# A change to a kernel

A Trainium2 kernel in raw Bass. Each change is traced through the code before it is run; then its result is given, and at the end why.

## The inputs

From the reference program:

~~~python
kernel_name = 'mk_gnn_resnorm_d4_gnn_r8_5d72dd'
~~~

The reference program's inputs, by name, type and shape:

~~~text
x: float32 [6250, 128]
src: int32 [106250]
dst: int32 [106250]
edge_attr_32: float32 [106250, 32]
edge_type_8: int32 [106250]
L0_gnn_coeffs_t: float32 [3]
L0_gnn_lin_weight: float32 [3, 128, 128]
L0_gnn_lin_bias: float32 [3, 128]
L0_gnn_att_src: float32 [3, 1, 4, 32]
L0_gnn_att_dst: float32 [3, 1, 4, 32]
L1_gnn_W1: float32 [160, 256]
L1_gnn_b1: float32 [256]
L1_gnn_g1: float32 [256]
L1_gnn_be1: float32 [256]
L1_gnn_W2: float32 [256, 128]
L1_gnn_b2: float32 [128]
L1_gnn_Wu: float32 [256, 128]
L1_gnn_bu: float32 [128]
L1_gnn_gu: float32 [128]
L1_gnn_beu: float32 [128]
L2_gnn_W: float32 [8, 128, 128]
L2_gnn_bias_term: float32 [8, 128]
L2_gnn_gate_weight: float32 [8, 128, 1]
L2_gnn_gate_bias: float32 [8, 1]
L2_gnn_loop_weight: float32 [128, 128]
L3_gnn_W: float32 [128, 128]
L3_gnn_att_src: float32 [1, 4, 32]
L3_gnn_att_dst: float32 [1, 4, 32]
L3_gnn_bias: float32 [128]
L3_gnn_gamma: float32 [128]
L3_gnn_beta: float32 [128]
~~~

## The kernel

This version passes the check below. Parts that the changes do not touch are left out, as marked.

~~~python
import concourse.bass as bass
from concourse import mybir
import numpy as np
from collections import namedtuple
from contextlib import ExitStack, contextmanager
F32 = mybir.dt.float32
I32 = mybir.dt.int32
ALU = mybir.AluOpType
ACT = mybir.ActivationFunctionType
AX = mybir.AxisListType
MAX_OVER_PARTITIONS = bass.bass_isa.ReduceOp.max
P = 128
F = 128
H = 4
C = F // H
HID = 2 * F
# ... lines 17 to 22 stand in the diff
ONE, AS = F, F + 1
SUMS = AS + H
EPS = 1e-5
SOFTMAX_EPS = 1e-16
SLOPE = 0.2
SPREAD = 40.0
RSQRT_SEED = 0x5F3759DF
Shapes = namedtuple("Shapes", "N E NT NP NW NG NB NBATCH BN")
Step = namedtuple("Step", "n slot visit group col base")
def shapes_of(n, e):
# ... lines 33 to 36 left out
    ng = -(-e // (GE * RING)) * RING
    return Shapes(n, e, nt, nt * P, nt * P + P, ng, nb, nt // nb, nb * P)
def wait(eng, sem, value):
    if isinstance(value, int) and value <= 0:
        return
    eng.wait_ge(sem, value)
def drive(eng, sh, stages, fast):
# ... lines 44 to 60 stand in the diff
        with eng.Fori(1, sh.NG // RING) as i:
            for k in range(RING):
                at(i * RING + k, k, i)
    for n in range(sh.NG, sh.NG + most):
        at(n, n % RING, n // RING)
class Net:
    def __init__(self, nc, ctx, sh, ins, out):
        self.nc, self.ctx, self.sh, self.ins, self.out = nc, ctx, sh, ins, out
        self.phases = 0
        def sb(name, shape, dt=F32):
            return ctx.enter_context(nc.sbuf_tensor(name, shape, dt))
        self.x = sb("x_nodes", [P, sh.NT, F])
        self.acc = sb("acc_t", [P, 2, sh.NW])
        self.h_self = self.acc[:, 1, 0:sh.NT * P].rearrange("p (t f) -> p t f", f=F)
        self.den = sb("den_t", [1 + H, sh.NW])
        self.adc = sb("adc", [P, sh.NT, 2 * H])
        self.a_self = sb("a_self", [P, sh.NT, H])
        self.ident = sb("ident", [P, P])
        self.iota_row = sb("iota_row", [P, P])
# ... lines 80 to 83 left out
        self.fast_base = sb("fast_base", [P, sh.NG])
        self.slow_base = sb("slow_base", [P, sh.NT])
        self.base_i = sb("base_i", [1, sh.NG], I32)
        self.fits = sb("fits", [1, 1], I32)
# ... lines 88 to 91 left out
        self.mlp_table = dram("mlp_table", (sh.NP, HID))
        self.rel_table = dram("rel_table", (sh.NP * R, F))
        self.rel_index = dram("rel_index", (sh.NG, P, T), I32)
@contextmanager
def phase(net, names, rings=()):
    nc = net.nc
    net.phases += 1
    tag = f"_{net.phases}"
    sems = {n: nc.alloc_semaphore(n + tag) for n in names}
    for n in rings:
        sems[n] = [nc.alloc_semaphore(f"{n}{i}{tag}") for i in range(RING)]
    handles = []
    for s in sems.values():
        handles += s if isinstance(s, list) else [s]
    with ExitStack() as ctx:
        def sb(name, shape, dt=F32):
            return ctx.enter_context(nc.sbuf_tensor(name + tag, shape, dt))
        def ps(name, shape):
            return ctx.enter_context(nc.psum_tensor(name + tag, shape, F32))
        scope = namedtuple("Scope", ["sb", "ps", "block"] + list(sems))
        with nc.Block() as block:
            yield scope(sb, ps, block, **sems)
    nc.clear_and_free_semaphores(handles)
    nc.all_engine_barrier()
def spread(ap, shape):
    return ap.broadcast_to(shape)
def tiled(ap, n, width):
# ... lines 119 to 137 stand in the diff
    dve.tensor_reduce(mean, v, AX.X, ALU.add)
    dve.drain()
    dve.tensor_scalar(mean, mean, 1.0 / F, None, ALU.mult)
    dve.drain()
    dve.tensor_tensor(v, v, tiled(mean, n, F), ALU.subtract)
    dve.drain()
    dve.tensor_tensor(square, v, v, ALU.mult)
    dve.drain()
    dve.tensor_reduce(var, square, AX.X, ALU.add)
# ... lines 147 to 153 stand in the diff
    names = ["loaded", "combined", "turned", "turned_copied", "folded", "folded_copied",
             "checked", "check_copied", "check_turned", "index_in", "index_done", "index_out",
             "flag_max", "flag_row"]
    with phase(net, names) as s:
        lw = s.sb("lin_w", [P, 3, F])
        mix = s.sb("mix", [P, 3])
# ... lines 160 to 170 left out
        dst_i = s.sb("dst_i", [P, sh.NG, T], I32)
        src_i = s.sb("src_i", [P, sh.NG, T], I32)
        typ_i = s.sb("typ_i", [P, sh.NG, T], I32)
        rel = s.sb("rel", [P, sh.NG, T])
        base_row = s.sb("base_row", [1, sh.NG])
        worst = s.sb("worst", [P, 2])
        worst_all = s.sb("worst_all", [P, 1])
        slow_i = s.sb("slow_i", [P, sh.NT], I32)
# ... lines 179 to 183 left out
        @s.block.sync
        def _(sp):
            loads = [
# ... lines 187 to 198 left out
                (net.iota_row[:, :], a["iota"].partition_broadcast(P)),
# ... lines 200 to 208 left out
            with nc.allow_non_contiguous_dma(reason="small weights, once"):
                for to, of in loads:
                    sp.dma_start(to, of).then_inc(s.loaded, 16)
# ... lines 212 to 214 left out
        @s.block.vector
        def _(dve):
            dve.wait_ge(s.loaded, 16 * LOADS)
            def mixed(out, parts):
                nc.vector.tensor_scalar(out, parts[0], mix[0:out.shape[0], 0:1], None, ALU.mult)
                for b in (1, 2):
                    dve.drain()
                    nc.vector.scalar_tensor_tensor(out, parts[b], mix[0:out.shape[0], b:b + 1], out, ALU.mult, ALU.add)
# ... lines 223 to 236 left out
            for l in range(2):
                for k in range(2):
                    nc.vector.tensor_scalar(fold[:, l, k * H:k * H + H], heads[:, :], acol[:, l, k:k + 1], None, ALU.mult)
# ... lines 240 to 249 left out
            nc.vector.scalar_tensor_tensor(src_i[:, :, :].rearrange("p g t -> p (g t)"), src_i[:, :, :].rearrange("p g t -> p (g t)"),
                                           float(R), typ_i[:, :, :].rearrange("p g t -> p (g t)"), ALU.mult, ALU.add)
# ... lines 252 to 273 left out
        def _(pool):
# ... lines 275 to 277 left out
        def _(pe):
# ... lines 279 to 286 left out
            nc.tensor.matmul(pb[:, 0:sh.NG], net.ones_row[:, :], base_row[:, :], start=True, stop=True).then_inc(s.check_copied, 1)
def gat_tables(net, layer, keep_self):
    nc, sh = net.nc, net.sh
    names = ["x_staged", "x_turned", "xt_ready", "product", "evacuated", "stored",
             "bound", "bound_all", "adc_done", "adc_stored", "zero_done", "sp_passed"]
    with phase(net, names) as s:
# ... lines 293 to 295 left out
        most = s.sb("most", [P, H])
        part = s.sb("part", [P, H])
        most_all = s.sb("most_all", [P, H])
        work = s.sb("work", [P, sh.NT, H])
# ... lines 300 to 304 left out
        @s.block.scalar
        def _(act):
            with act.Fori(0, sh.NBATCH) as i:
                wait(act, s.x_turned, i)
                nc.scalar.copy(xb[:, :, :], net.x[:, bass.ds(i * sh.NB, sh.NB), :]).then_inc(s.x_staged, 1)
# ... lines 310 to 312 left out
        @s.block.tensor
        def _(pe):
            with pe.Fori(0, sh.NBATCH) as i:
                pe.wait_ge(s.x_staged, i + 1)
                wait(pe, s.xt_ready, i)
                for t in range(sh.NB):
                    last = nc.tensor.transpose(px[:, t, :], xb[:, t, :], net.ident[:, :])
                last.then_inc(s.x_turned, 1)
                pe.wait_ge(s.xt_ready, i + 1)
                wait(pe, s.evacuated, i)
                for t in range(sh.NB):
                    nc.tensor.matmul(ph[:, t, 0:TAB + 1], xt[:, t, :], w[:, :], start=True, stop=False)
                    last = nc.tensor.matmul(ph[:, t, 0:TAB + 1], net.ones_row[:, :], row[:, :], start=False, stop=True)
                last.then_inc(s.product, 1)
        @s.block.vector
        def _(dve):
            nc.vector.memset(tab[:, :, :], 0.0)
            nc.vector.memset(most[:, :], -3.0e38)
            dve.drain()
            with dve.Fori(0, sh.NBATCH) as i:
# ... lines 333 to 335 left out
                nc.vector.tensor_copy(net.adc[:, bass.ds(i * sh.NB, sh.NB), 0:H], ph[:, 0:sh.NB, SUMS:SUMS + H])
                nc.vector.tensor_reduce(part[:, :], ph[:, 0:sh.NB, AS:AS + H].rearrange("p t h -> p h t"), AX.X, ALU.max)
                if keep_self:
                    nc.vector.tensor_copy(net.h_self[:, bass.ds(i * sh.NB, sh.NB), :], ph[:, 0:sh.NB, 0:F])
                    nc.vector.tensor_copy(net.a_self[:, bass.ds(i * sh.NB, sh.NB), :], ph[:, 0:sh.NB, AS:AS + H])
                dve.drain()
                nc.vector.tensor_tensor(most[:, :], most[:, :], part[:, :], ALU.max)
# ... lines 343 to 347 left out
            nc.vector.tensor_tensor(work[:, :, :], net.adc[:, :, 0:H], over_tiles(most_all[:, :], sh.NT, H), ALU.add)
            dve.drain()
            nc.vector.scalar_tensor_tensor(net.adc[:, :, H:2 * H], work[:, :, :], SLOPE, work[:, :, :], ALU.mult, ALU.max)
            dve.drain().then_inc(s.adc_done, 1)
        @s.block.gpsimd
        def _(pool):
# ... lines 354 to 356 left out
            nc.gpsimd.partition_all_reduce(most_all[:, :], most[:, :], P, MAX_OVER_PARTITIONS).then_inc(s.bound_all, 1)
        @s.block.sync
        def _(sp):
            with sp.Fori(0, sh.NBATCH) as i:
                sp.wait_ge(s.evacuated, i + 1)
                sp.sem_inc(s.sp_passed, 1)
                sp.dma_start(table[:, bass.ds(i * sh.NB, sh.NB), :], tab[:, :, :]).then_inc(s.stored, 16)
# ... lines 364 to 369 left out
def pick(eng, net, program):
    if net.only is not None:
        program(net.only)
        return
    fits = eng.value_load(net.fits[0:1, 0:1], min_val=0, max_val=1)
    with eng.If(fits == 1):
        program(True)
    with eng.Else():
        program(False)
def window(eng, net, st, fast):
    if not fast:
        return st.base
    return eng.value_load(net.base_i[0:1, bass.ds(st.group, 1)], min_val=0, max_val=net.sh.NP - 1)
def base_column(net, st, fast):
    table = net.fast_base if fast else net.slow_base
    return table[:, bass.ds(st.col, 1)]
def edge_pass(net, kind):
    nc, sh, a = net.nc, net.sh, net.ins
# ... lines 388 to 401 stand in the diff
            adw = s.sb("adw", [P, RING, 2 * H])
            hot_t = s.sb("hot_t", [P, 2, GE])
            iota_base = s.sb("iota_base", [P, 2])
            z = s.sb("z", [P, 2, T * H])
            z2 = s.sb("z2", [P, 2, T * H])
            sums = s.sb("sums", [P, 2, SUMS])
            p_adc = [s.ps(f"p_adc{k}", [P, T, 64]) for k in range(2)]
# ... lines 409 to 421 stand in the diff
            p_sum = [s.ps(f"p_sum{k}", [P, 512]) for k in range(2)]
        table = net.gat_table if gat else net.mlp_table if mlp else net.rel_table
        indices = net.rel_index if rel else a["src_cols"]
        def depth(fast, k):
            return k if fast else 1
        @s.block.sync
        def _(sp):
            def load(st, fast):
                ring = depth(fast, RING)
                wait(sp, s.onehot, st.n - ring + 1)
                if gat:
                    wait(sp, s.turned_onehot, st.n - ring + 1)
                    wait(sp, s.adc_gathered, st.n - ring + 1)
                if mlp:
                    wait(sp, s.summed, st.n - ring + 1)
                wait(sp, s.gathered[st.slot], st.visit * 16 * T)
                sp.sem_inc(s.sp_passed, 1)
                sp.dma_start(idx[:, st.slot, :], indices[bass.ds(st.group, 1), :, :].rearrange("g p t -> p (g t)")).then_inc(s.index_in[st.slot], 16)
                sp.dma_start(dsts[:, st.slot, :], a["dst_cols"][bass.ds(st.group, 1), :, :].rearrange("g p t -> p (g t)")).then_inc(s.operands_in[st.slot], 16)
                if gat:
                    first = window(sp, net, st, fast)
# ... lines 443 to 454 stand in the diff
            def gather(st, fast):
                pool.wait_ge(s.index_in[st.slot], (st.visit + 1) * 16)
                wait(pool, s.summed, st.n - depth(fast, RING) + 1)
                pool.sem_inc(s.pool_passed, 1)
                for t in range(T):
                    pool.indirect_dma_start(
# ... lines 461 to 476 stand in the diff
                    dve.drain()
                    nc.vector.tensor_scalar(hot_t[:, k, :], drow[:, st.slot, :], iota_base[:, k:k + 1], None, ALU.is_equal).then_inc(s.turned_onehot, 1)
            def logits(st, fast):
                k = st.slot % 2
                dve.wait_ge(s.adc_gathered, st.n + 1)
                dve.wait_ge(s.gathered[st.slot], (st.visit + 1) * 16 * T)
                wait(dve, s.weights_ready, st.n - depth(fast, 2) + 1)
                zk = z[:, k, :].rearrange("p (t h) -> p t h", h=H)
                z2k = z2[:, k, :].rearrange("p (t h) -> p t h", h=H)
                nc.vector.tensor_tensor(zk, rows[:, st.slot, :, AS:AS + H], p_adc[k][:, :, 0:H], ALU.add)
                dve.drain()
                nc.vector.scalar_tensor_tensor(z2[:, k, :], z[:, k, :], SLOPE, z[:, k, :], ALU.mult, ALU.max)
                dve.drain()
                nc.vector.tensor_tensor(zk, z2k, p_adc[k][:, :, H:2 * H], ALU.subtract)
                dve.drain()
                nc.vector.tensor_scalar(z[:, k, :], z[:, k, :], 0.0, None, ALU.min).then_inc(s.logits, 1)
            def weigh(st, fast):
                dve.wait_ge(s.weights_ready, st.n + 1)
# ... lines 495 to 516 stand in the diff
                k = st.slot % 2
                first = window(dve, net, st, fast)
                if gat:
                    dve.wait_ge(s.sums_turned, st.n + 1)
                    part, dpart = net.acc[:, 0, bass.ds(first, P)], net.den[:, bass.ds(first, P)]
                    nc.vector.tensor_tensor(part, part, p_turn[k][:, 0:P], ALU.add)
                    nc.vector.tensor_tensor(dpart, dpart, p_turn[k][0:1 + H, P:2 * P], ALU.add)
                elif mlp:
                    dve.wait_ge(s.summed, st.n + 1)
                    part = net.acc[:, :, bass.ds(first, P)]
                    nc.vector.tensor_tensor(part, part, p_sum[k][:, :, :], ALU.add)
                else:
                    dve.wait_ge(s.summed, st.n + 1)
                    part = net.acc[:, 0, bass.ds(first, P)]
# ... lines 531 to 557 stand in the diff
        def _(act):
            def weights(st, fast):
                k = st.slot % 2
                act.wait_ge(s.logits, st.n + 1)
                nc.scalar.activation(rows[:, st.slot, :, AS:AS + H], z[:, k, :].rearrange("p (t h) -> p t h", h=H), ACT.Exp).then_inc(s.weights_ready, 1)
            def copy_sums(st, fast):
                k = st.slot % 2
                act.wait_ge(s.summed, st.n + 1)
                wait(act, s.sums_turned, st.n - depth(fast, 2) + 1)
# ... lines 567 to 576 stand in the diff
                act.wait_ge(s.scaled, st.n + 1)
# ... lines 578 to 588 stand in the diff
        @s.block.tensor
        def _(pe):
            def spread_adc(st, fast):
                k = st.slot % 2
                pe.wait_ge(s.turned_onehot, st.n + 1)
                pe.wait_ge(s.operands_in[st.slot], (st.visit + 1) * operands)
                wait(pe, s.logits, st.n - depth(fast, 2) + 1)
                for t in range(T):
                    last = nc.tensor.matmul(p_adc[k][:, t, 0:2 * H], hot_t[:, k, t * P:(t + 1) * P], adw[:, st.slot, :], start=True, stop=True)
                last.then_inc(s.adc_gathered, 1)
# ... lines 599 to 608 stand in the diff
                if gat:
                    pe.wait_ge(s.messages, st.n + 1)
                    wait(pe, s.sums_copied, st.n - depth(fast, 2) + 1)
                    for t in range(T):
                        last = nc.tensor.matmul(p_sum[k][:, 0:SUMS], hot[:, st.slot, t, :], rows[:, st.slot, t, 0:SUMS], start=(t == 0), stop=(t == T - 1))
                elif mlp:
                    pe.wait_ge(s.hidden, st.n + 1)
                    wait(pe, s.added, st.n - depth(fast, 2) + 1)
                    for b in range(2):
                        for t in range(T):
                            last = nc.tensor.matmul(p_sum[k][:, b, :], rows[:, st.slot, t, b * F:(b + 1) * F], hot[:, st.slot, t, :], start=(t == 0), stop=(t == T - 1))
                else:
                    pe.wait_ge(s.onehot, st.n + 1)
                    pe.wait_ge(s.gathered[st.slot], (st.visit + 1) * 16 * T)
                    wait(pe, s.added, st.n - depth(fast, 2) + 1)
                    for t in range(T):
                        last = nc.tensor.matmul(p_sum[k][:, 0:P], rows[:, st.slot, t, :], hot[:, st.slot, t, :], start=(t == 0), stop=(t == T - 1))
                last.then_inc(s.summed, 1)
            def turn(st, fast):
                k = st.slot % 2
                pe.wait_ge(s.sums_copied, st.n + 1)
                wait(pe, s.added, st.n - depth(fast, 2) + 1)
                nc.tensor.transpose(p_turn[k][:, 0:P], sums[:, k, 0:F], net.ident[:, :])
# ... lines 632 to 646 stand in the diff
def gat_finish(net, last):
    nc, sh, a = net.nc, net.sh, net.ins
    names = ["vec_in", "staged", "turned", "used", "e_logits", "e_ready", "done", "stored", "sp_passed"]
    with phase(net, names) as s:
        accb = s.sb("accb", [P, sh.NB, P])
        denb = s.sb("denb", [1 + H, sh.NB, P])
        o = s.sb("o", [P, sh.NB, F])
        sq = s.sb("sq", [P, sh.NB, F])
        stats = s.sb("stats", [P, 5, sh.NB])
# ... lines 656 to 661 left out
        @s.block.sync
        def _(sp):
            if not last:
                return
            for k, name in enumerate(("bias", "gamma", "beta")):
                sp.dma_start(vec[:, k, :], a[f"L3_gnn_{name}"].partition_broadcast(P)).then_inc(s.vec_in, 16)
            with sp.Fori(0, sh.NBATCH) as i:
                sp.wait_ge(s.done, i + 1)
                sp.sem_inc(s.sp_passed, 1)
                sp.dma_start(out[:, bass.ds(i * sh.NB, sh.NB), :], net.x[:, bass.ds(i * sh.NB, sh.NB), :]).then_inc(s.stored, 16)
            sp.wait_ge(s.stored, sh.NBATCH * 16)
        @s.block.scalar
        def _(act):
            with act.Fori(0, sh.NBATCH) as i:
                wait(act, s.turned, i)
                nc.scalar.copy(accb[:, :, :], net.acc[:, 0, bass.ds(i * sh.BN, sh.BN)].rearrange("p (t n) -> p t n", n=P))
                nc.scalar.copy(denb[:, :, :], net.den[:, bass.ds(i * sh.BN, sh.BN)].rearrange("p (t n) -> p t n", n=P))
                act.drain().then_inc(s.staged, 1)
                if last:
                    act.wait_ge(s.e_logits, i + 1)
                    nc.scalar.activation(e[:, :, :], e[:, :, :], ACT.Exp).then_inc(s.e_ready, 1)
        @s.block.tensor
        def _(pe):
# ... lines 685 to 691 left out
        @s.block.vector
        def _(dve):
            if last:
                dve.wait_ge(s.vec_in, 48)
            with dve.Fori(0, sh.NBATCH) as i:
                tiles = bass.ds(i * sh.NB, sh.NB)
# ... lines 698 to 702 left out
                if last:
                    nc.vector.tensor_tensor(rd[:, :, :], net.a_self[:, tiles, :], net.adc[:, tiles, 0:H], ALU.add)
                    dve.drain()
                    nc.vector.scalar_tensor_tensor(e[:, :, :], rd[:, :, :], SLOPE, rd[:, :, :], ALU.mult, ALU.max)
                    dve.drain()
                    nc.vector.tensor_tensor(e[:, :, :], e[:, :, :], net.adc[:, tiles, H:2 * H], ALU.subtract)
                    dve.drain().then_inc(s.e_logits, 1)
                    dve.wait_ge(s.e_ready, i + 1)
                    nc.vector.tensor_tensor(by_head(sq[:, :, :]), by_head(net.h_self[:, tiles, :]), per_head(e[:, :, :]), ALU.mult)
                dve.wait_ge(s.turned, i + 1)
                if last:
# ... lines 714 to 722 left out
                if last:
                    nc.vector.tensor_tensor(by_head(o[:, :, :]), by_head(o[:, :, :]), per_head(e[:, :, :]), ALU.mult)
                else:
                    nc.vector.tensor_tensor(by_head(o[:, :, :]), by_head(pa[:, 0:nb, :]), per_head(e[:, :, :]), ALU.mult)
                dve.drain().then_inc(s.used, 1)
                if last:
                    nc.vector.tensor_tensor(o[:, :, :], o[:, :, :], over_tiles(vec[:, 0, :], nb, F), ALU.add)
                    dve.drain()
                    layer_norm(nc, o[:, :, :], o[:, :, :], sq[:, :, :], stats, nb)
                    dve.drain()
                    nc.vector.tensor_tensor(o[:, :, :], o[:, :, :], over_tiles(vec[:, 1, :], nb, F), ALU.mult)
                    dve.drain()
                    nc.vector.tensor_tensor(o[:, :, :], o[:, :, :], over_tiles(vec[:, 2, :], nb, F), ALU.add)
# ... lines 736 to 740 left out
                layer_norm(nc, net.x[:, tiles, :], o[:, :, :], sq[:, :, :], stats, nb)
                dve.drain().then_inc(s.done, 1)
def mlp_tables(net):
    nc, sh, a = net.nc, net.sh, net.ins
    names = ["w_in", "w_done", "x_staged", "x_turned", "xt_ready", "product", "evacuated", "stored",
             "sp_passed"]
    with phase(net, names) as s:
# ... lines 748 to 757 left out
        def _(pool):
# ... lines 759 to 761 left out
        def _(act):
            with act.Fori(0, sh.NBATCH) as i:
                wait(act, s.x_turned, i)
                nc.scalar.copy(xb[:, :, :], net.x[:, bass.ds(i * sh.NB, sh.NB), :]).then_inc(s.x_staged, 1)
# ... lines 766 to 769 left out
        def _(pe):
            pe.wait_ge(s.w_done, 1)
            with pe.Fori(0, sh.NBATCH) as i:
                pe.wait_ge(s.x_staged, i + 1)
                wait(pe, s.xt_ready, i)
                for t in range(sh.NB):
                    last = nc.tensor.transpose(px[:, t, :], xb[:, t, :], net.ident[:, :])
                last.then_inc(s.x_turned, 1)
                pe.wait_ge(s.xt_ready, i + 1)
                wait(pe, s.evacuated, i)
                for t in range(sh.NB):
                    nc.tensor.matmul(ph[:, t, :], xt[:, t, :], w[:, :], start=True, stop=False)
                    last = nc.tensor.matmul(ph[:, t, :], net.ones_row[:, :], b[:, :], start=False, stop=True)
                last.then_inc(s.product, 1)
        @s.block.vector
        def _(dve):
# ... lines 786 to 800 left out
        def _(sp):
            sp.dma_start(w[:, :], a["L1_gnn_W1"][0:F, :]).then_inc(s.w_in, 16)
            sp.dma_start(b[:, :], a["L1_gnn_b1"].unsqueeze(0)).then_inc(s.w_in, 16)
            with sp.Fori(0, sh.NBATCH) as i:
                sp.wait_ge(s.evacuated, i + 1)
                sp.sem_inc(s.sp_passed, 1)
                sp.dma_start(table[:, bass.ds(i * sh.NB, sh.NB), :], tab[:, :, :]).then_inc(s.stored, 16)
            sp.wait_ge(s.stored, sh.NBATCH * 16)
def mlp_finish(net):
    nc, sh, a = net.nc, net.sh, net.ins
    names = ["w_in", "b2_zero", "x_staged", "x_turned", "xt_ready", "agg", "agg_ready", "product", "read",
             "normed", "activated"]
    with phase(net, names) as s:
# ... lines 814 to 823 left out
        stats = s.sb("stats", [P, 5, sh.NB])
# ... lines 825 to 827 left out
        half = sh.BN // 2
        at_tiles = at[:, :, :].rearrange("p j n -> p (j n)").rearrange("p (t n) -> p t n", n=P)
        @s.block.sync
        def _(sp):
            sp.wait_ge(s.b2_zero, 1)
            for to, of in [(w2[:, :, :], a["L1_gnn_W2"].rearrange("(k p) o -> p k o", p=P)),
# ... lines 834 to 838 left out
                sp.dma_start(to, of).then_inc(s.w_in, 16)
        @s.block.scalar
        def _(act):
            with act.Fori(0, sh.NBATCH) as i:
                wait(act, s.x_turned, i)
                nc.scalar.copy(xb[:, :, :], net.x[:, bass.ds(i * sh.NB, sh.NB), :]).then_inc(s.x_staged, 1)
# ... lines 845 to 848 left out
                nc.scalar.copy(at[:, :, :], pg[:, :, 0:half]).then_inc(s.agg_ready, 1)
# ... lines 850 to 852 left out
        def _(pe):
            pe.wait_ge(s.w_in, 96)
            with pe.Fori(0, sh.NBATCH) as i:
                pe.wait_ge(s.x_staged, i + 1)
                wait(pe, s.xt_ready, i)
                for t in range(sh.NB):
                    last = nc.tensor.transpose(px[:, t, :], xb[:, t, :], net.ident[:, :])
                last.then_inc(s.x_turned, 1)
                wait(pe, s.agg_ready, i)
                for j in range(2):
# ... lines 863 to 865 left out
                    last = nc.tensor.matmul(pg[:, j, 0:half], b2[:, :], net.den[:, nodes], start=False, stop=True)
                last.then_inc(s.agg, 1)
# ... lines 868 to 870 left out
                for t in range(sh.NB):
                    nc.tensor.matmul(pu[:, t, :], xt[:, t, :], wu[:, 0, :], start=True, stop=False)
                    nc.tensor.matmul(pu[:, t, :], at_tiles[:, t, :], wu[:, 1, :], start=False, stop=False)
                    last = nc.tensor.matmul(pu[:, t, :], net.ones_row[:, :], bu[:, :], start=False, stop=True)
                last.then_inc(s.product, 1)
        @s.block.vector
        def _(dve):
# ... lines 878 to 899 left out
def rel_tables(net):
    nc, sh, a = net.nc, net.sh, net.ins
    names = ["w_in", "folded", "x_staged", "x_turned", "xt_ready", "product", "scaled", "gate_ready",
             "stored0", "stored1", "sp_passed"]
    with phase(net, names) as s:
# ... lines 905 to 910 left out
        work = s.sb("work", [P, R, F])
# ... lines 912 to 922 left out
        def _(pool):
            nc.gpsimd.memset(net.acc[:, 0, :], 0.0)
        @s.block.scalar
        def _(act):
            with act.Fori(0, sh.NBATCH) as i:
                wait(act, s.x_turned, i)
                nc.scalar.copy(xb[:, :, :], net.x[:, bass.ds(i * sh.NB, sh.NB), :]).then_inc(s.x_staged, 1)
                act.wait_ge(s.x_turned, i + 1)
                nc.scalar.copy(xt[:, :, :], px[:, 0:sh.NB, :]).then_inc(s.xt_ready, 1)
                for t in range(sh.NB):
                    act.wait_ge(s.product, i * sh.NB + t + 1)
                    if t >= 2:
                        act.wait_ge(s.scaled, i * sh.NB + t - 1)
                    else:
                        wait(act, s.scaled, i * sh.NB)
                    nc.scalar.activation(gate[:, t % 2, :], pg[t % 2][:, 0:R], ACT.Sigmoid).then_inc(s.gate_ready, 1)
        @s.block.tensor
        def _(pe):
            pe.wait_ge(s.folded, 1)
            with pe.Fori(0, sh.NBATCH) as i:
                pe.wait_ge(s.x_staged, i + 1)
                for t in range(sh.NB):
                    last = nc.tensor.transpose(px[:, t, :], xb[:, t, :], net.ident[:, :])
                last.then_inc(s.x_turned, 1)
                pe.wait_ge(s.xt_ready, i + 1)
                for t in range(sh.NB):
                    k = t % 2
                    if t >= 2:
                        pe.wait_ge(s.scaled, i * sh.NB + t - 1)
                    else:
                        wait(pe, s.scaled, i * sh.NB)
# ... lines 954 to 961 left out
        def _(dve):
# ... lines 963 to 973 left out
            with dve.Fori(0, sh.NBATCH) as i:
                for t in range(sh.NB):
# ... lines 976 to 978 left out
                    nc.vector.tensor_tensor(tab[:, k, :, :], ph[k][:, :, :], tiled(gate[:, k, :], R, F), ALU.mult).then_inc(s.scaled, 1)
        @s.block.sync
        def _(sp):
            for to, of in [(w[:, :, :], a["L2_gnn_W"].rearrange("r i o -> i r o")),
# ... lines 983 to 985 left out
                sp.dma_start(to, of).then_inc(s.w_in, 16)
            with sp.Fori(0, sh.NBATCH) as i:
                for t in range(sh.NB):
                    sp.wait_ge(s.scaled, i * sh.NB + t + 1)
                    sp.sem_inc(s.sp_passed, 1)
                    sp.dma_start(table[bass.ds(i * sh.NB + t, 1), :, :].rearrange("t p c -> p (t c)"),
# ... lines 992 to 994 left out
def rel_finish(net):
    nc, sh, a = net.nc, net.sh, net.ins
    names = ["w_in", "x_staged", "x_turned", "xt_ready", "product", "read"]
    with phase(net, names) as s:
# ... lines 999 to 1004 left out
        stats = s.sb("stats", [P, 5, sh.NB])
        px = s.ps("px", [P, 8, P])
        pu = s.ps("pu", [P, 8, P])
        @s.block.sync
        def _(sp):
            sp.dma_start(lw[:, :], a["L2_gnn_loop_weight"]).then_inc(s.w_in, 16)
        @s.block.scalar
        def _(act):
            with act.Fori(0, sh.NBATCH) as i:
                wait(act, s.product, i)
                nc.scalar.copy(xb[:, :, :], net.x[:, bass.ds(i * sh.NB, sh.NB), :]).then_inc(s.x_staged, 1)
                nc.scalar.copy(ab[:, :, :], net.acc[:, 0, bass.ds(i * sh.BN, sh.BN)].rearrange("p (t n) -> p t n", n=P))
# ... lines 1017 to 1019 left out
        @s.block.tensor
        def _(pe):
            pe.wait_ge(s.w_in, 16)
            with pe.Fori(0, sh.NBATCH) as i:
                pe.wait_ge(s.x_staged, i + 1)
                for t in range(sh.NB):
                    last = nc.tensor.transpose(px[:, t, :], xb[:, t, :], net.ident[:, :])
                last.then_inc(s.x_turned, 1)
                pe.wait_ge(s.xt_ready, i + 1)
                wait(pe, s.read, i)
                for t in range(sh.NB):
                    nc.tensor.matmul(pu[:, t, :], ab[:, t, :], net.ident[:, :], start=True, stop=False)
                    last = nc.tensor.matmul(pu[:, t, :], xt[:, t, :], lw[:, :], start=False, stop=True)
                last.then_inc(s.product, 1)
        @s.block.vector
        def _(dve):
            nb = sh.NB
            with dve.Fori(0, sh.NBATCH) as i:
                tiles = bass.ds(i * nb, nb)
# ... lines 1039 to 1041 left out
                layer_norm(nc, net.x[:, tiles, :], o[:, :, :], sq[:, :, :], stats, nb)
                dve.drain()
def build(nc, sh, ins, out, only=None):
    with ExitStack() as ctx:
        net = Net(nc, ctx, sh, ins, out)
        net.only = only
        prepare(net)
        gat_tables(net, 0, keep_self=False)
        edge_pass(net, "gat")
        gat_finish(net, last=False)
# ... lines 1052 to 1057 left out
        gat_tables(net, 1, keep_self=True)
        edge_pass(net, "gat")
        gat_finish(net, last=True)
WEIGHTS = ["L0_gnn_coeffs_t", "L0_gnn_lin_weight", "L0_gnn_lin_bias", "L0_gnn_att_src", "L0_gnn_att_dst",
           "L1_gnn_W1", "L1_gnn_b1", "L1_gnn_g1", "L1_gnn_be1", "L1_gnn_W2", "L1_gnn_b2", "L1_gnn_Wu",
# ... lines 1063 to 1065 left out
def layout(sh, inputs):
    def padded(a, n, fill):
        out = np.full((n,) + a.shape[1:], fill, a.dtype)
        out[:a.shape[0]] = a
        return out
    arrays = {k: np.ascontiguousarray(inputs[k]) for k in WEIGHTS}
    ep = sh.NG * GE
    src, dst, typ = (padded(np.asarray(inputs[k]), ep, fill) for k, fill in
                     (("src", sh.N), ("dst", sh.N), ("edge_type_8", 0)))
    edge = padded(np.asarray(inputs["edge_attr_32"]), ep, 0)
    arrays["x"] = padded(np.asarray(inputs["x"]), sh.NP, 0)
    for name, v in (("src_cols", src), ("dst_cols", dst), ("type_cols", typ)):
# ... lines 1078 to 1084 stand in the diff
    arrays["ones"] = np.ones(P, dtype=np.float32)
    arrays["heads"] = np.kron(np.eye(H), np.ones((C, 1))).astype(np.float32)
    return arrays
def program(nc, inputs, only=None):
    sh = shapes_of(inputs["x"].shape[0], inputs["src"].shape[0])
    arrays, aps = {}, {}
    for name, v in layout(sh, inputs).items():
        arrays[f"in_{name}"] = v
        aps[name] = nc.dram_tensor(f"in_{name}", v.shape, mybir.dt.from_np(v.dtype), kind="ExternalInput").ap()
    out = nc.dram_tensor("out", (sh.NP, F), F32, kind="ExternalOutput").ap()
    build(nc, sh, aps, out, only)
    return arrays
def kernel(**inputs):
# ... lines 1098 to 1100 left out
    arrays = program(nc, inputs)
    r = run_bass_kernel_spmd(nc, [arrays], core_ids=[0])
    return r.results[0]["out"][:inputs["x"].shape[0]]
~~~

## The check

Each version is built for the chip and then run in the instruction-level simulator with its race detector on. The run must end, and the outputs must be finite and agree with the reference within bounds. A version can fail by a data race, a semaphore race, a deadlock, NaN or inf, wrong values, a read of memory that it has not written, or a refusal by the build. The simulator fills memory that was never written with NaN and refuses most reads of bytes that still belong to an earlier tile.

## Change 1, to the kernel above

~~~diff
--- before.py
+++ after.py
@@ -17,6 +17,7 @@
 ED = 32
 R = 8
 T = 8
+STACK = P // 32
 GE = T * P
 RING = 4
 TAB = 136
@@ -44,17 +45,18 @@
     if not fast:
         with eng.Fori(0, sh.NG) as g:
             with eng.Fori(0, sh.NT) as k:
-                n = g * sh.NT + k
-                for stage, _ in stages:
-                    stage(Step(n, 0, n, g, k, k * P))
+                for stage, lags in stages:
+                    stage(*[Step(g * sh.NT + k, 0, g * sh.NT + k, g, k, k * P)] * len(lags))
         return
     def at(n, k, visit):
-        for stage, lag in stages:
-            if isinstance(n, int) and not 0 <= n - lag < sh.NG:
-                continue
-            m = n - lag
-            stage(Step(m, (k - lag) % RING, visit + (k - lag) // RING, m, m, None))
-    most = max(lag for _, lag in stages)
+        for stage, lags in stages:
+            steps = []
+            for lag in lags:
+                inside = not isinstance(n, int) or 0 <= n - lag < sh.NG
+                steps.append(Step(n - lag, (k - lag) % RING, visit + (k - lag) // RING, n - lag, n - lag, None) if inside else None)
+            if any(st is not None for st in steps):
+                stage(*steps)
+    most = max(max(lags) for _, lags in stages)
     for n in range(RING):
         at(n, n, 0)
     if sh.NG > RING:
@@ -119,19 +121,18 @@
     return ap.unsqueeze(2).broadcast_to([P, n, width])
 def over_tiles(ap, n, width):
     return ap.unsqueeze(1).broadcast_to([P, n, width])
-def rsqrt(nc, y, work, v, half):
+RSQRT_STEPS = 11
+def rsqrt_step(nc, j, y, work, v, half):
     dve = nc.vector
-    dve.tensor_scalar(half.bitcast(I32), v.bitcast(I32), 1, None, ALU.logical_shift_right)
-    dve.drain()
-    dve.tensor_scalar(y.bitcast(I32), half.bitcast(I32), -1.0, float(RSQRT_SEED), ALU.mult, ALU.add)
-    dve.drain()
-    for _ in range(3):
-        dve.tensor_tensor(work, y, y, ALU.mult)
-        dve.drain()
-        dve.scalar_tensor_tensor(half, work, -0.5, v, ALU.mult, ALU.mult)
-        dve.drain()
-        dve.scalar_tensor_tensor(y, half, 1.5, y, ALU.add, ALU.mult)
-        dve.drain()
+    if j == 0:
+        return dve.tensor_scalar(half.bitcast(I32), v.bitcast(I32), 1, None, ALU.logical_shift_right)
+    if j == 1:
+        return dve.tensor_scalar(y.bitcast(I32), half.bitcast(I32), -1.0, float(RSQRT_SEED), ALU.mult, ALU.add)
+    if j % 3 == 2:
+        return dve.tensor_tensor(work, y, y, ALU.mult)
+    if j % 3 == 0:
+        return dve.scalar_tensor_tensor(half, work, -0.5, v, ALU.mult, ALU.mult)
+    return dve.scalar_tensor_tensor(y, half, 1.5, y, ALU.add, ALU.mult)
 def layer_norm(nc, out, v, square, stats, n):
     dve = nc.vector
     mean, var, y, work, half = (stats[:, k, 0:n] for k in range(5))
@@ -147,7 +148,9 @@
     dve.drain()
     dve.tensor_scalar(var, var, 1.0 / F, EPS, ALU.mult, ALU.add)
     dve.drain()
-    rsqrt(nc, y, work, var, half)
+    for j in range(RSQRT_STEPS):
+        rsqrt_step(nc, j, y, work, var, half)
+        dve.drain()
     return dve.tensor_tensor(out, v, tiled(y, n, F), ALU.mult)
 def prepare(net):
     nc, sh, a = net.nc, net.sh, net.ins
@@ -388,14 +391,14 @@
     gat, mlp, rel = (kind == k for k in ("gat", "mlp", "rel"))
     names = ["always", "weights_in", "onehot", "turned_onehot", "adc_gathered", "logits", "weights_ready",
              "messages", "summed", "sums_copied", "sums_turned", "added", "edge_product", "pre", "squared",
-             "scaled", "hidden", "pool_passed", "sp_passed"]
+             "scaled", "hidden", "w1e_zero", "rsqrt_steps", "pool_passed", "sp_passed"]
     width = TAB if gat else HID if mlp else F
     rings = ["index_in", "operands_in", "gathered"]
     with phase(net, names, rings) as s:
         idx = s.sb("idx", [P, RING, T], I32)
         dsts = s.sb("dsts", [P, RING, T], I32)
         rows = s.sb("rows", [P, RING, T, width])
-        reld = s.sb("reld", [P, 2, T])
+        reld = s.sb("reld", [P, RING, T])
         hot = s.sb("hot", [P, RING, T, P])
         if gat:
             drow = s.sb("drow", [P, RING, GE], I32)
@@ -409,13 +412,13 @@
             p_sum = [s.ps(f"p_sum{k}", [P, 512]) for k in range(2)]
             p_turn = [s.ps(f"p_turn{k}", [P, 512]) for k in range(2)]
         if mlp:
-            eat = s.sb("eat", [ED, RING, GE])
-            w1e = s.sb("w1e", [ED, HID])
-            w1em = s.sb("w1em", [ED, 1])
+            eat = s.sb("eat", [P, RING, T // STACK, P])
+            w1e = s.sb("w1e", [P, STACK, HID])
+            w1em = s.sb("w1em", [P, 1])
             gamma = s.sb("gamma", [P, HID])
             beta = s.sb("beta", [P, HID])
             junk = s.sb("junk", [P, T, HID])
-            stats = s.sb("stats", [P, 2, 4, T])
+            stats = s.sb("stats", [P, RING, 4, T])
             p_pre = [s.ps(f"p_pre{k}", [P, T // 2, HID]) for k in range(2)]
             p_sum = [s.ps(f"p_sum{k}", [P, 2, P]) for k in range(2)]
         if rel:
@@ -443,12 +446,14 @@
                     sp.dma_start(drow[:, st.slot, :], a["dst_rows"][bass.ds(st.group, 1), :].rearrange("g e -> (g e)").partition_broadcast(P)).then_inc(s.operands_in[st.slot], 16)
                     sp.dma_start(adw[:, st.slot, :], net.adc_table[bass.ds(first, P), :]).then_inc(s.operands_in[st.slot], 16)
                 if mlp:
-                    sp.dma_start(eat[:, st.slot, :], a["edge_t"][bass.ds(st.group, 1), :, :].rearrange("g k e -> k (g e)")).then_inc(s.operands_in[st.slot], 16)
+                    sp.dma_start(eat[:, st.slot, :, :], a["edge_t"][bass.ds(st.group, 1), :, :, :].rearrange("g k h e -> k (g h) e")).then_inc(s.operands_in[st.slot], 16)
             if mlp:
-                sp.dma_start(w1e[:, :], a["L1_gnn_W1"][F:F + ED, :]).then_inc(s.weights_in, 16)
+                sp.wait_ge(s.w1e_zero, 1)
+                for j in range(STACK):
+                    sp.dma_start(w1e[j * ED:(j + 1) * ED, j, :], a["L1_gnn_W1"][F:F + ED, :]).then_inc(s.weights_in, 16)
                 sp.dma_start(gamma[:, :], a["L1_gnn_g1"].partition_broadcast(P)).then_inc(s.weights_in, 16)
                 sp.dma_start(beta[:, :], a["L1_gnn_be1"].partition_broadcast(P)).then_inc(s.weights_in, 16)
-            pick(sp, net, lambda fast: drive(sp, sh, [(lambda st: load(st, fast), 0)], fast))
+            pick(sp, net, lambda fast: drive(sp, sh, [(lambda st: load(st, fast), [0])], fast))
         operands = 48 if gat else 32 if mlp else 16
         @s.block.gpsimd
         def _(pool):
@@ -461,16 +466,24 @@
                         out=rows[:, st.slot, t, :], out_offset=None, in_=table[:, :],
                         in_offset=bass.IndirectOffsetOnAxis(ap=idx[:, st.slot, t:t + 1], axis=0),
                     ).then_inc(s.gathered[st.slot], 16)
-            pick(pool, net, lambda fast: drive(pool, sh, [(lambda st: gather(st, fast), 0)], fast))
+            pick(pool, net, lambda fast: drive(pool, sh, [(lambda st: gather(st, fast), [0])], fast))
         @s.block.vector
         def _(dve):
+            def one_hot_half(st, half):
+                tt = slice(half * T // 2, (half + 1) * T // 2)
+                return nc.vector.tensor_tensor(hot[:, st.slot, tt, :], tiled(reld[:, st.slot, tt], T // 2, P),
+                                               over_tiles(net.iota_row[:, :], T // 2, P), ALU.is_equal)
+            def relative(st, fast):
+                dve.wait_ge(s.operands_in[st.slot], (st.visit + 1) * operands)
+                wait(dve, s.summed, st.n - depth(fast, RING) + 1)
+                return nc.vector.tensor_scalar(reld[:, st.slot, :], dsts[:, st.slot, :], base_column(net, st, fast), None, ALU.subtract)
             def one_hot(st, fast):
                 k = st.slot % 2
                 dve.wait_ge(s.operands_in[st.slot], (st.visit + 1) * operands)
                 wait(dve, s.summed, st.n - depth(fast, RING) + 1)
-                nc.vector.tensor_scalar(reld[:, k, :], dsts[:, st.slot, :], base_column(net, st, fast), None, ALU.subtract)
-                dve.drain()
-                nc.vector.tensor_tensor(hot[:, st.slot, :, :], tiled(reld[:, k, :], T, P), over_tiles(net.iota_row[:, :], T, P), ALU.is_equal).then_inc(s.onehot, 1)
+                nc.vector.tensor_scalar(reld[:, st.slot, :], dsts[:, st.slot, :], base_column(net, st, fast), None, ALU.subtract)
+                dve.drain()
+                nc.vector.tensor_tensor(hot[:, st.slot, :, :], tiled(reld[:, st.slot, :], T, P), over_tiles(net.iota_row[:, :], T, P), ALU.is_equal).then_inc(s.onehot, 1)
                 if gat:
                     wait(dve, s.adc_gathered, st.n - depth(fast, 2) + 1)
                     nc.vector.tensor_tensor(iota_base[:, k:k + 1], net.iota_col[:, :], base_column(net, st, fast), ALU.add)
@@ -495,22 +508,41 @@
                 hr = rows[:, st.slot, :, 0:F].rearrange("p t (h c) -> p t h c", c=C)
                 wt = rows[:, st.slot, :, AS:AS + H].unsqueeze(3).broadcast_to([P, T, H, C])
                 nc.vector.tensor_tensor(hr, hr, wt, ALU.mult).then_inc(s.messages, 1)
-            def pre(st, fast):
-                k = st.slot % 2
-                dve.wait_ge(s.gathered[st.slot], (st.visit + 1) * 16 * T)
-                for half in range(2):
+            def variance(st, j):
+                var, y, work, half = (stats[:, st.slot, q, :] for q in range(4))
+                if j == 0:
+                    dve.wait_ge(s.squared, st.n + 1)
+                    nc.vector.tensor_scalar(var, var, 1.0 / HID, EPS, ALU.mult, ALU.add).then_inc(s.rsqrt_steps, 1)
+                else:
+                    dve.wait_ge(s.rsqrt_steps, st.n * (RSQRT_STEPS + 1) + j)
+                    rsqrt_step(nc, j - 1, y, work, var, half).then_inc(s.rsqrt_steps, 1)
+            def pre_tile(st, t, fast):
+                half, j = divmod(t, T // 2)
+                if j == 0:
                     dve.wait_ge(s.edge_product, 2 * st.n + half + 1)
-                    tt = slice(half * T // 2, (half + 1) * T // 2)
-                    nc.vector.tensor_tensor(rows[:, st.slot, tt, :], rows[:, st.slot, tt, :], p_pre[half][:, :, :], ALU.add).then_inc(s.pre, 1)
+                nc.vector.tensor_tensor(rows[:, st.slot, t, :], rows[:, st.slot, t, :], p_pre[half][:, j, :], ALU.add).then_inc(s.pre, 1)
+            def front(st, back, ago, fast):
+                for j in range(RSQRT_STEPS + 1):
+                    if back is not None and fast:
+                        variance(back, j)
+                    if st is not None and j == 0:
+                        dve.wait_ge(s.gathered[st.slot], (st.visit + 1) * 16 * T)
+                        relative(st, fast)
+                    if st is not None and j < T:
+                        pre_tile(st, j, fast)
+                    if st is not None and j == T:
+                        one_hot_half(st, 0)
+                    if st is not None and j == T + 1:
+                        one_hot_half(st, 1).then_inc(s.onehot, 1)
+                    if ago is not None and fast and j == T + 2:
+                        add(ago, fast)
             def scale(st, fast):
-                k = st.slot % 2
-                dve.wait_ge(s.squared, st.n + 1)
-                var, y, work, half = (stats[:, k, j, :] for j in range(4))
-                nc.vector.tensor_scalar(var, var, 1.0 / HID, EPS, ALU.mult, ALU.add)
-                dve.drain()
-                rsqrt(nc, y, work, var, half)
+                if not fast:
+                    for j in range(RSQRT_STEPS + 1):
+                        variance(st, j)
+                dve.wait_ge(s.rsqrt_steps, (st.n + 1) * (RSQRT_STEPS + 1))
                 for t in range(T):
-                    nc.vector.scalar_tensor_tensor(rows[:, st.slot, t, :], rows[:, st.slot, t, :], stats[:, k, 1, t:t + 1], gamma[:, :], ALU.mult, ALU.mult)
+                    nc.vector.scalar_tensor_tensor(rows[:, st.slot, t, :], rows[:, st.slot, t, :], stats[:, st.slot, 1, t:t + 1], gamma[:, :], ALU.mult, ALU.mult)
                 dve.drain()
                 nc.vector.tensor_tensor(rows[:, st.slot, :, :], rows[:, st.slot, :, :], over_tiles(beta[:, :], T, HID), ALU.add).then_inc(s.scaled, 1)
             def add(st, fast):
@@ -531,27 +563,32 @@
                     nc.vector.tensor_tensor(part, part, p_sum[k][:, 0:P], ALU.add)
                 dve.drain().then_inc(s.added, 1)
             if mlp:
-                dve.wait_ge(s.weights_in, 48)
-                nc.vector.tensor_reduce(w1em[:, :], w1e[:, :], AX.X, ALU.add)
-                dve.drain()
-                nc.vector.tensor_scalar(w1em[:, :], w1em[:, :], -1.0 / HID, None, ALU.mult)
-                dve.drain()
-                nc.vector.tensor_scalar(w1e[:, :], w1e[:, :], w1em[:, 0:1], None, ALU.add)
-                dve.drain()
+                nc.vector.memset(w1e[:, :, :], 0.0)
+                dve.drain().then_inc(s.w1e_zero, 1)
+                dve.wait_ge(s.weights_in, 16 * (STACK + 2))
+                for j in range(STACK):
+                    block = w1e[j * ED:(j + 1) * ED, j, :]
+                    mean = w1em[j * ED:(j + 1) * ED, :]
+                    nc.vector.tensor_reduce(mean, block, AX.X, ALU.add)
+                    dve.drain()
+                    nc.vector.tensor_scalar(mean, mean, -1.0 / HID, None, ALU.mult)
+                    dve.drain()
+                    nc.vector.tensor_scalar(block, block, mean, None, ALU.add)
+                    dve.drain()
             dve.drain().then_inc(s.always, 1)
             def program(fast):
                 def of(stage):
-                    return lambda st: stage(st, fast)
+                    return lambda *steps: stage(*steps, fast)
                 if gat:
-                    stages = [(of(logits), 1), (of(one_hot), 0), (of(weigh), 1), (of(add), 2)]
+                    stages = [(of(logits), [1]), (of(one_hot), [0]), (of(weigh), [1]), (of(add), [2])]
                     if not fast:
-                        stages = [(of(one_hot), 0), (of(logits), 0), (of(weigh), 0), (of(add), 0)]
+                        stages = [(of(one_hot), [0]), (of(logits), [0]), (of(weigh), [0]), (of(add), [0])]
                 elif mlp:
-                    stages = [(of(one_hot), 0), (of(pre), 0), (of(scale), 1), (of(add), 2)]
+                    stages = [(of(front), [0, 1, 3]), (of(scale), [1])]
                     if not fast:
-                        stages = [(of(one_hot), 0), (of(pre), 0), (of(scale), 0), (of(add), 0)]
+                        stages = [(of(front), [0, 0, 0]), (of(scale), [0]), (of(add), [0])]
                 else:
-                    stages = [(of(one_hot), 0), (of(add), 1)]
+                    stages = [(of(one_hot), [0]), (of(add), [1])]
                 drive(dve, sh, stages, fast)
             pick(dve, net, program)
         @s.block.scalar
@@ -567,10 +604,11 @@
                 nc.scalar.copy(sums[:, k, :], p_sum[k][:, 0:SUMS]).then_inc(s.sums_copied, 1)
             def square(st, fast):
                 k = st.slot % 2
-                wait(act, s.scaled, st.n - depth(fast, 2) + 1)
-                act.wait_ge(s.pre, 2 * st.n + 2)
+                wait(act, s.scaled, st.n - depth(fast, RING) + 1)
                 for t in range(T):
-                    nc.scalar.activation(junk[:, t, :], rows[:, st.slot, t, :], ACT.Square, accum_out=stats[:, k, 0, t:t + 1])
+                    if t % 4 == 0:
+                        act.wait_ge(s.pre, T * st.n + t + 4)
+                    nc.scalar.activation(junk[:, t, :], rows[:, st.slot, t, :], ACT.Square, accum_out=stats[:, st.slot, 0, t:t + 1])
                 act.drain().then_inc(s.squared, 1)
             def gelu(st, fast):
                 k = st.slot % 2
@@ -578,11 +616,11 @@
                 nc.scalar.activation(rows[:, st.slot, :, :], rows[:, st.slot, :, :], ACT.Gelu).then_inc(s.hidden, 1)
             def program(fast):
                 def of(stage):
-                    return lambda st: stage(st, fast)
+                    return lambda *steps: stage(*steps, fast)
                 if gat:
-                    stages = [(of(weights), 1), (of(copy_sums), 1)]
+                    stages = [(of(weights), [1]), (of(copy_sums), [1])]
                 else:
-                    stages = [(of(square), 0), (of(gelu), 1 if fast else 0)]
+                    stages = [(of(square), [0]), (of(gelu), [1 if fast else 0])]
                 drive(act, sh, stages, fast)
             if not rel:
                 pick(act, net, program)
@@ -599,10 +637,9 @@
             def edges(st, fast):
                 pe.wait_ge(s.operands_in[st.slot], (st.visit + 1) * operands)
                 for half in range(2):
-                    wait(pe, s.pre, 2 * st.n - 1 + half if fast else 2 * st.n)
+                    wait(pe, s.pre, T * st.n - T // 2 * (1 - half) if fast else T * st.n)
                     for j in range(T // 2):
-                        t = half * (T // 2) + j
-                        last = nc.tensor.matmul(p_pre[half][:, j, :], eat[:, st.slot, t * P:(t + 1) * P], w1e[:, :], start=True, stop=True)
+                        last = nc.tensor.matmul(p_pre[half][:, j, :], eat[:, st.slot, half, :], w1e[:, j, :], start=True, stop=True)
                     last.then_inc(s.edge_product, 1)
             def add_up(st, fast):
                 k = st.slot % 2
@@ -632,15 +669,15 @@
                 nc.tensor.transpose(p_turn[k][0:1 + H, P:2 * P], sums[:, k, ONE:SUMS], net.ident[:, :]).then_inc(s.sums_turned, 1)
             def program(fast):
                 def of(stage):
-                    return lambda st: stage(st, fast)
+                    return lambda *steps: stage(*steps, fast)
                 if gat:
-                    stages = [(of(turn), 2), (of(spread_adc), 0), (of(add_up), 1)]
+                    stages = [(of(turn), [2]), (of(spread_adc), [0]), (of(add_up), [1])]
                     if not fast:
-                        stages = [(of(spread_adc), 0), (of(add_up), 0), (of(turn), 0)]
+                        stages = [(of(spread_adc), [0]), (of(add_up), [0]), (of(turn), [0])]
                 elif mlp:
-                    stages = [(of(edges), 0), (of(add_up), 1 if fast else 0)]
+                    stages = [(of(edges), [0]), (of(add_up), [2 if fast else 0])]
                 else:
-                    stages = [(of(add_up), 0)]
+                    stages = [(of(add_up), [0])]
                 drive(pe, sh, stages, fast)
             pe.wait_ge(s.always, 1)
             pick(pe, net, program)
@@ -1078,7 +1115,8 @@
         arrays[name] = np.ascontiguousarray(v.reshape(sh.NG, T, P).transpose(0, 2, 1))
     arrays["dst_rows"] = dst.reshape(sh.NG, GE)
     arrays["dst_first"] = np.ascontiguousarray(dst[::GE])
-    arrays["edge_t"] = np.ascontiguousarray(edge.reshape(sh.NG, GE, ED).transpose(0, 2, 1))
+    edge = edge.reshape(sh.NG, T // STACK, STACK, P, ED).transpose(0, 2, 4, 1, 3)
+    arrays["edge_t"] = np.ascontiguousarray(edge).reshape(sh.NG, STACK * ED, T // STACK, P)
     arrays["window_starts"] = np.arange(sh.NT, dtype=np.int32) * P
     arrays["ident"] = np.eye(P, dtype=np.float32)
     arrays["iota"] = np.arange(P, dtype=np.float32)
~~~

### Trace

1. Hunks in order.
- `STACK = P // 32` = 4.
- `drive`: each stage carries a list of lags and gets one Step per lag, `None` outside 0..NG-1.
- `rsqrt` becomes `rsqrt_step`, 11 undrained steps; `layer_norm` drains after each.
- Semaphores `w1e_zero` and `rsqrt_steps` are added.
- `reld` goes from 2 to RING slots.
- `eat` becomes [P, RING, 2, P], `w1e` [P, 4, HID], `w1em` [P, 1], `stats` RING slots.
- SP: `edge_t` load reshaped, four block loads of `w1e` after `w1e_zero`.
- DVE: `one_hot_half`, `relative`, `variance`, `pre_tile`, `front` replace mlp's `one_hot` and `pre`; `scale` rewritten; `w1e` setup per block; stage lists front [0,1,3], scale [1].
- ACT: `square` waits per four tiles, RING depth.
- PE: `edges` multiplies K=128 blocks; mlp `add_up` lag becomes 2.
- Host: `edge_t` repacked.

2. `drive`. Prologue n=0 with lags [0,1,3] gives `front(Step0, None, None)`; n=1 gives back=0; n=3 gives ago=0. In the `Fori`, n is a register at least 4, so all three steps exist. Tail n=NG gives st None, back=NG-1, ago=NG-3; n=NG+2 gives only ago=NG-1. In `front`, `ago` runs at j=10, inside range(12). Slots: k=0, lag 3 gives (0-3)%4=1 and visit-1, which is group n-3. `lambda *steps: stage(*steps, fast)` passes the right argument counts, and single lags pass one Step. Closed.

3. Does the stacked product give the same numbers? `edge.reshape(NG,2,4,P,ED).transpose(0,2,4,1,3)` puts tile t=4h+j at rows 32j..32j+31, column block h. `matmul(p_pre[half][:, j, :], eat[:, st.slot, half, :], w1e[:, j, :])` contracts all 128 rows, and `w1e[:, j, :]` is zero outside rows 32j..32j+31. The result for t=5 (half 1, j 1) is tile 5's product. Output is HID=256 floats, 1 KiB, within a bank; `start=True, stop=True` on each. Closed.

4. Who writes `w1e`? The memset covers it, `dve.drain().then_inc(s.w1e_zero, 1)`, SP waits 1, four DMAs plus gamma and beta give 96 = 16*(4+2), which DVE waits for. `block` and `mean` both start at partition 32j, so quadrants agree. Each dependent op has a drain. PE waits `always`, which follows. Closed. SBUF: `eat` falls from 16 KiB to 4 KiB per partition and `w1e` rises from 1 to 4 KiB; the sum shrinks.

5. PSUM `p_pre` reuse. `edges(n)` half 0 waits pre ≥ 8n-4, half 1 waits 8n. For n=1: 4 means tiles 0..3 of group 0 were read from `p_pre[0]`; 8 means `p_pre[1]` was read. For n=0 the values -4 and 0 are skipped. Closed by `.then_inc(s.pre, 1)` on each tile.

6. Can the pipeline lock? At iteration n, DVE `front(n)` needs edge_product of n, from PE's `edges(n)`, which sits behind `add_up(n-3)`. That needs hidden(n-3), from gelu at ACT iteration n-2, from `scale(n-3)` at DVE iteration n-2; and added ≥ n-4, that is `add(n-5)`, DVE iteration n-2. `variance(n-1, 0)` needs squared ≥ n, from `square(n-1)`, whose pre counts come from `front(n-1)` and whose scaled wait is n-4. `add(n-3)` needs summed ≥ n-2, from PE iteration n-1. `relative(n)` needs summed ≥ n-3, earlier still. Every edge points to an earlier iteration or earlier code. No cycle.

7. `stats` slots. `square(n)` writes slot n%4 after scaled ≥ n-3, so `scale(n-4)` is through. `variance(n-1, j)` waits rsqrt_steps = 12(n-1)+j before step j, so each of the 12 dependent ops waits for the one before it; `scale` waits 12n before reading y. The increments all come from DVE in order. Closed.

8. `hot` to PE in mlp: `add_up` waits `hidden`, not `onehot`. `scaled` for group n comes after `scale`'s drain, which follows both halves of group n's one-hot on DVE, and hidden follows scaled. Closed. `hot` overwrite: `relative` waits summed ≥ n-3, ahead of the halves. Closed. SP's reload of `dsts` waits `onehot`, attached to the second half; `eat` is covered by its `summed` wait. Closed.

9. `reld` inside `front`. `relative` writes `reld[:, st.slot, :]` at j=0; `one_hot_half(st, 0)` reads it at j=8. The removed mlp path through `one_hot` had `dve.drain()` between the two. What orders them now? For n≥1 on the fast path: `variance(back, 1)` is issued after `relative`, and `variance(back, 2)` waits for its increment, so the DVE has completed past `relative` long before j=8. Those iterations hold.

10. And for n=0? `back` is None, so `variance` is never called. The DVE stream is: wait gathered, wait operands_in, `relative(0)`, wait edge_product ≥ 1, tiles 0..3, wait edge_product ≥ 2, tiles 4..7, `one_hot_half(0, 0)`, `one_hot_half(0, 1)`. Does the edge_product ≥ 2 wait help? PE reaches it through `edges(0)`: `operands_in` and pre thresholds -4 and 0, both skipped. It depends on nothing DVE did after `always`. The increments of `pre` are waited on by ACT and PE, never by DVE here. `pre_tile` carries no drain. So between the write of `reld` slot 0 and its read there is no drain and no DVE wait that implies the write completed.

11. Does issue order suffice? The Trainium skill's VectorE page says the pipeline flush is not a data-visibility fence and that a same-engine read-after-write is treated as needing a semaphore. It also measures that one intervening DVE op removes the stale read on silicon; here eight stand between. The value is therefore likely right in practice, but the check includes a race detector, for which an observed distance is no ordering edge. Other DVE producers and readers in the printed code are separated by `dve.drain()` or a semaphore, the 12 `variance` steps included.

12. The slow path has the same gap on every visit: `if back is not None and fast` is false, so `relative`, eight tiles and the halves run with nothing between. Whichever branch `pick` takes, the first mlp group meets it.

13. Weighing: layout, counts, slots and progress all close. The one open access is `reld` at the first group, an unordered write and read on DVE, met on every schedule. The forecast is a data race; the remaining doubt is whether the detector accepts eight intervening in-order DVE instructions as enough.

Verdict before the run: it fails with a data race (chance of passing: 27 in 100).

### Result

The version failed with a data race.

~~~text
RaceCondition: Single-core race (core 0)
READ(reld_6) without proper synchronization with prior op WRITE(reld_6) which is DVE instruction #1401, but this READ is only synchronized with DVE instructions through #1400.
Prior Instruction I-2574 : DVE TensorScalarPtr wait:S[operands_in0_6]>=32 out=[dt.float32@reld_6_set:[[32, 128], [1, 8]]] in=[dt.int32@dsts_6_set:[[32, 128], [1, 8]], dt.float32@fast_base_set:[[104, 128], [1, 1]]] op0=AluOpType.subtract reverse0=False op1=AluOpType.bypass reverse1=False apply_transpose=False is_tensor_scalar_addr=False is_scalar_tensor_tensor=False is_tensor_tensor_scan=False negate_second_output=False 
Current Instruction I-2585 : DVE TensorTensor out=[dt.float32@hot_6_set:[[4096, 128], [1, 512]]] in=[dt.float32@reld_6_set:[[32, 128], [1, 4], [0, 128]], dt.float32@iota_row_set:[[128, 128], [0, 4], [1, 128]]] op=AluOpType.is_equal 
~~~

## Trying a fix

Steps 9 to 12 found this. WRITE I-2574, DVE #1401, is `relative` filling `reld_6` from `fast_base`; READ I-2585, four columns, is `one_hot_half(st, 0)`, synchronized only through #1400. One `dve.drain()` before the first half serves group 0, later groups and the slow branch.

~~~diff
--- before.py
+++ after.py
@@ -532,4 +532,5 @@
                         pre_tile(st, j, fast)
                     if st is not None and j == T:
+                        dve.drain()
                         one_hot_half(st, 0)
                     if st is not None and j == T + 1:
~~~

The drain stands after `relative` and before both readers of `reld`, so it completes the write on both branches, with or without `back`. It adds no semaphore, count or storage, and it waits for no other engine, so it cannot lock the pipeline. The interleaved `variance` steps and lags stay. The remaining risk is a fault behind this one, in the new `stats`, `rows` or `p_pre` traffic, whose orderings recount cleanly. Chance of passing: 88 in 100.

The patched version passed the check.

The run confirms that the reported pair is now ordered and that the check meets no second fault behind it; the patched version was not run on a chip. The drain cures the fault and keeps the change's stages and lags. For later groups on the fast path, already ordered by `variance`, it is more order than needed: it also completes `pre_tile(st, 7)` and `variance(back, 8)` before the first half starts, while the waits of `variance` already covered tiles 0 to 6. By the same reasoning a drain only where `back is None or not fast` would also do, but that version was not run.

## Why change 1 failed

The rule is the message's: a same-engine read needs synchronization with the write, and issue order is not enough. The VectorE page likewise says that the pipeline flush does not make such a read safe. Before the change, the `dve.drain()` in `one_hot` protected these lines.

On a chip, likely only the checker objects: the page measured that one intervening DVE op removes the stale read, though not for this pair.

The trace in hindsight. Steps 9 and 10 decided it, and both hold. The result settles the doubt in steps 11 and 13: the detector does not accept eight intervening DVE instructions as an ordering. The failing run's message does not show the slow-path gap of step 12, since it names `fast_base`. The patched version closes that gap as well, because its drain stands outside any `fast` condition.

To carry over. When a drain between two dependent VectorE instructions is replaced by interleaved work, check every path on which the stage that supplies the wait is absent; here these are the first trip and the slow path.
